# A change to a kernel

A Trainium2 kernel in raw Bass. Each change is traced through the code before it is run; then its result is given, and at the end why.

## The inputs

From the reference program:

~~~python
kernel_name = 'mk_prb_d1_jaxref_r8_18a394'
~~~

The reference program's inputs, by name, type and shape:

~~~text
L0_attn_x: float32 [8, 512, 128]
L0_attn_c_attn_w: float32 [384, 128]
L0_attn_c_attn_b: float32 [384]
L0_attn_q2l_w: float32 [32, 8]
L0_attn_q2l_b: float32 [32]
L0_attn_kv2l_w: float32 [32, 8]
L0_attn_kv2l_b: float32 [32]
L0_attn_l2o_w: float32 [8, 32]
L0_attn_l2o_b: float32 [8]
L0_attn_wqk_w: float32 [32, 32]
L0_attn_wqk_b: float32 [32]
L0_attn_cproj_w: float32 [128, 128]
L0_attn_cproj_b: float32 [128]
L0_ffn_router_w: float32 [7, 128]
L0_ffn_routing_bias: float32 [7]
L0_ffn_sw1: float32 [352, 128]
L0_ffn_sw2: float32 [128, 352]
L0_ffn_sw3: float32 [352, 128]
L0_ffn_ew1: float32 [7, 352, 128]
L0_ffn_ew2: float32 [7, 128, 352]
L0_ffn_ew3: float32 [7, 352, 128]
~~~

## The kernel

This version passes the check below. Parts that the changes do not touch are left out, as marked.

~~~python
import numpy as np
import concourse.bass as bass
from concourse import mybir
from contextlib import ExitStack
F32 = mybir.dt.float32
F32R = mybir.dt.float32r
BF16 = mybir.dt.bfloat16
I32 = mybir.dt.int32
U32 = mybir.dt.uint32
ALU = mybir.AluOpType
ACT = mybir.ActivationFunctionType
AX = mybir.AxisListType
B, T, C = 8, 512, 128
H = 16
HD = C // H
L = 32
I = 352
E = 7
P = 128
N = B * T
NT = N // P
HG = P // L
G_PER_PAIR = H // HG
PAIRS = B // 2
PT = 2 * T
QT = T // P
STEPS = PAIRS * H
GROUPS = STEPS // HG
SLOTS = 5
SBANKS = 3
KROWS = 3 * L
SROWS = KROWS + 2
# ... lines 33 to 36 left out
PW = [T - P * j for j in range(QT)]
PCOLS = T + P
IC = [P, P, I - 2 * P]
TC = 512
TT = TC // P
CHUNKS = N // TC
CW = C + 2
YRING = 4
ETILES = NT + E - 1
ETABLE = ETILES + 2
MASKED = -3.0e38
SCALE = float(L) ** -0.5
FIRST, LAST = -11, STEPS + 2
# ... lines 50 to 60 left out
def packed(table, width, **parts):
    out = np.zeros((P, width), np.float32)
    for name, where in table.items():
        part = np.asarray(parts[name], np.float32)
        out[:, where] = part.reshape(P, -1)
    return out
def key_tile(b, slot):
    return slot if b == 0 else QT - 1 - slot
def prob_at(b, j):
    return (j if b == 0 else QT - 1 - j), (0 if 2 * PW[j] < PCOLS else PCOLS - PW[j])
# ... lines 71 to 99 left out
def build(nc, d, out):
    ctx = ExitStack()
    with ctx:
# ... lines 103 to 106 left out
        bank = [ctx.enter_context(nc.psum_tensor(f"bank{i}", [P, 512], F32)) for i in range(8)]
# ... lines 108 to 115 left out
        with attn_stack:
# ... lines 117 to 120 left out
            wl2 = sb("wl2", [KROWS, 4, P], F32R)
# ... lines 122 to 125 left out
def prologue(nc, d, bank, sem, early, tile_expert, wout, wl2, v_all, late, latent, sorted_x, out):
    tmp = ExitStack()
    with tmp:
# ... lines 129 to 139 left out
        wl2_raw = sb("wl2_raw", [KROWS, 4, P], F32)
# ... lines 141 to 167 left out
        before, cnt, nt_e, end_e, off_e = (sb(name, [P, E], F32) for name in ("before", "cnt", "nt_e", "end_e",
                                                                             "off_e"))
# ... lines 170 to 208 left out
        XT, VB, HB, QB, SY, FB = bank[0:2], bank[2:4], bank[0:4], bank[4:6], bank[6], bank[7]
        X3 = d["x"].rearrange("(t p) c -> p t c", p=P)
        with nc.Block() as block:
# ... lines 212 to 340 left out
            def _(pe):
# ... lines 342 to 348 left out
                def values(i):
                    for j in groups_of(i):
# ... lines 351 to 353 left out
                        for k, t in enumerate(VGROUPS[j]):
                            w = VC * 2 * HD
                            last = nc.tensor.matmul(VB[j % 2][:, w * k:w * (k + 1)], xnT[:, P * t:P * (t + 1)], wvr,
                                                    start=True, stop=True, skip_group_check=True)
                        last.then_inc(v_ready, 1)
                def fold_heads():
                    pe.wait_ge(fold_in, 16)
                    for g in range(G_PER_PAIR):
                        last = nc.tensor.matmul(FB[:, 0:C], oproj[:, g, :], kvT[:, g, :], start=(g == 0),
                                                stop=(g == G_PER_PAIR - 1), skip_group_check=True)
                    last.then_inc(m1_ready, 1)
                def fold_bias():
                    pe.wait_ge(m1_copied, 1)
                    for g in range(G_PER_PAIR):
                        last = nc.tensor.matmul(FB[:, C:C + 1], oproj[:, g, :], kvb, start=(g == 0),
                                                stop=(g == G_PER_PAIR - 1), skip_group_check=True)
                    last.then_inc(o_ready, 1)
# ... lines 371 to 399 left out
                def shared_hidden(c):
                    for k in range(3):
# ... lines 402 to 404 left out
                        for half in range(2):
                            cols = slice(half * I + P * k, half * I + P * k + IC[k])
                            last = split_product(HB[2 * (u % 2) + half][0:IC[k], :], w13sH[:, cols], w13sL[:, cols],
                                                 xcH[:, c % 2, :], xcL[:, c % 2, :])
                        last.then_inc(sh_ready, 1)
                def shared_out(c):
# ... lines 411 to 413 left out
                    for t in range(TT):
                        for k in range(3):
                            last = nc.tensor.matmul(SY[:, C * t:C * (t + 1)], hT[0:IC[k], c % 2, k, P * t:P * (t + 1)],
                                                    w2s[0:IC[k], k, :], start=(k == 0), stop=(k == 2),
                                                    skip_group_check=True)
                    last.then_inc(so_ready, 1)
# ... lines 420 to 441 left out
            def _(dve):
                def norm_stats(i):
                    dve.wait_ge(x_in[i], 16)
                    for t in range(TT * i, TT * (i + 1)):
                        last = nc.vector.bn_stats(stats[:, t, :], x[:, t, :])
                    last.then_inc(stats_ready, 1)
                    dve.wait_ge(stats_ready, i + 1)
                    for t in range(TT * i, TT * (i + 1)):
                        last = nc.vector.bn_aggr(mv[:, t, :], stats[:, t, :])
                    last.then_inc(mean_ready, 1)
# ... lines 452 to 464 left out
                    dve.wait_ge(o_spread, 1)
                    nc.vector.tensor_scalar(o_rep[:], ones, o_col[:, 0:1], None, ALU.mult).then_inc(o_spread, 1)
                def fold_out():
                    dve.wait_ge(wout_ready, 1)
                    nc.vector.tensor_copy(wout[:], FB[:, 2 * C:3 * C]).then_inc(wout_copied, 1)
                def fold_const():
                    dve.wait_ge(const_ready, 1)
                    nc.vector.tensor_tensor(const_row[:], FB[:, 3 * C:4 * C], cproj_b, ALU.add
                                            ).then_inc(const_copied, 1)
                FOLDS = {4: fold_heads, 5: fold_bias, 6: fold_out, 7: fold_const}
                for i in range(CHUNKS):
                    norm_stats(i)
                    if i:
                        inverse(i - 1)
                    if i in FOLDS:
                        FOLDS[i]()
                inverse(CHUNKS - 1)
                dve.wait_ge(wq_high, 1)
                nc.vector.tensor_tensor(wq1L[:].rearrange("p k c -> p (k c)"), wq1,
                                        wq1H[:].rearrange("p k c -> p (k c)").bitcast(F32), ALU.subtract
                                        ).then_inc(wq_low, 1)
                dve.wait_ge(wl_high, 1)
                nc.vector.tensor_tensor(wl2[L:2 * L, :, :], wl2_raw[L:2 * L, :, :], wl2[L:2 * L, :, :].bitcast(F32),
                                        ALU.subtract).then_inc(wl_low, 1)
                chained = [0]
                def chain(ins):
                    chained[0] += 1
                    ins.then_inc(routed, 1)
                    dve.wait_ge(routed, chained[0])
                def clip_logits():
                    dve.wait_ge(v_copied, len(VGROUPS))
# ... lines 496 to 506 stand in the diff
                    chain(nc.vector.tensor_reduce(ms[:], oh[:].rearrange("p e t -> p t e"), AX.X, ALU.max))
                    nc.vector.tensor_tensor(oh[:], oh[:], ms[:].unsqueeze(1).to_broadcast([P, E, NT]),
                                            ALU.is_equal).then_inc(onehot_ready, 1)
                def expert_weights():
                    chain(nc.vector.tensor_scalar(pm[:], pm[:], 1e-8, 1.0, ALU.max, ALU.min))
                    chain(nc.vector.tensor_scalar(small[:], pm[:], 0.5, 1e-8, ALU.add, ALU.add))
                    chain(nc.vector.tensor_scalar(small[:], small[:], 0.5, 2.0, ALU.max, ALU.min))
                    chain(nc.vector.reciprocal(small[:], small[:]))
                    chain(nc.vector.tensor_scalar(w_shared[:], small[:], 0.5, None, ALU.mult))
                    dve.wait_ge(xn_ready, NT)
                    chain(nc.vector.tensor_tensor(xn[:, :, C], small[:], pm[:], ALU.mult))
                    dve.sem_inc(weights_set, 1)
                def count_tokens():
                    dve.wait_ge(prefix_ready, 1)
                    chain(nc.vector.tensor_copy(tot[:].rearrange("p e t -> p (e t)"), FB[:, 2 * P:2 * P + E * NT]))
                    chain(nc.vector.tensor_tensor_scan(cum[:].rearrange("p e t -> p (e t)"),
                                                       tot[:].rearrange("p e t -> p (e t)"),
                                                       tot[:].rearrange("p e t -> p (e t)"), 0.0, ALU.add, ALU.bypass))
                    nc.vector.memset(before[:, 0:1], 0.0)
                    chain(nc.vector.tensor_copy(before[:, 1:E], cum[:, 0:E - 1, NT - 1]))
                    chain(nc.vector.tensor_tensor(cnt[:], cum[:, :, NT - 1], before[:], ALU.subtract))
                    chain(nc.vector.tensor_tensor(lg[:], cnt[:].unsqueeze(2).to_broadcast([P, E, NT]),
                                                  thresh.unsqueeze(1).to_broadcast([P, E, NT]), ALU.is_gt))
                    chain(nc.vector.tensor_reduce(nt_e[:], lg[:], AX.X, ALU.add))
                    chain(nc.vector.tensor_tensor_scan(end_e[:], nt_e[:], nt_e[:], 0.0, ALU.add, ALU.bypass))
                    chain(nc.vector.tensor_tensor(ge[:], tileno.unsqueeze(2).to_broadcast([P, ETABLE, E]),
                                                  end_e[:].unsqueeze(1).to_broadcast([P, ETABLE, E]), ALU.is_ge))
                    chain(nc.vector.tensor_reduce(te[:], ge[:], AX.X, ALU.add))
                    chain(nc.vector.tensor_scalar(tile_expert[:], te[:], float(E - 1), None, ALU.min))
                def token_slots():
                    chain(nc.vector.tensor_tensor(off_e[:], end_e[:], nt_e[:], ALU.subtract))
# ... lines 538 to 547 left out
                    dve.sem_inc(pos_ready, 1)
                def low(c):
                    dve.wait_ge(xc_high, c + 1)
                    nc.vector.tensor_tensor(xcL[:, c % 2, :], xnT[:, TC * c:TC * (c + 1)],
                                            xcH[:, c % 2, :].bitcast(F32), ALU.subtract).then_inc(xc_low, 1)
                def latent_low(c):
                    for k in range(2):
                        dve.wait_ge(qk_high, 2 * c + k + 1)
                        nc.vector.scalar_tensor_tensor(qkL[:, c % 2, k, :], QB[k][:], b1[:, k:k + 1],
                                                       qkH[:, c % 2, k, :].bitcast(F32), ALU.add, ALU.subtract
                                                       ).then_inc(qk_low, 1)
                def shared_gate(c):
                    for k in range(3):
                        u = 3 * c + k
                        dve.wait_ge(sh_silu, u + 1)
                        if c >= 2:
                            dve.wait_ge(so_ready, c - 1)
                        nc.vector.tensor_tensor(hT[0:IC[k], c % 2, k, :], h1[0:IC[k], u % 2, :],
                                                HB[2 * (u % 2) + 1][0:IC[k], :], ALU.mult).then_inc(sh_gate, 1)
                def shared_add(c):
                    dve.wait_ge(so_ready, c + 1)
                    dve.wait_ge(x_const, c + 1)
                    for t in range(TT * c, TT * (c + 1)):
                        last = nc.vector.scalar_tensor_tensor(x[:, t, :], SY[:, C * (t % TT):C * (t % TT + 1)],
                                                              w_shared[:, t:t + 1], x[:, t, :], ALU.mult, ALU.add)
                    last.then_inc(so_added, 1)
                low(0)
                clip_logits()
                for c in range(CHUNKS):
                    if c + 1 < CHUNKS:
                        low(c + 1)
# ... lines 579 to 591 stand in the diff
    KQ = sb("KQ", [P, 2, SLOTS, PT], F32R)
    KH, KL, QH, QL = range(4)
    tk1 = sb("tk1", [P, PT], F32)
    tk2 = sb("tk2", [P, PT], F32)
    tq1 = sb("tq1", [P, PT], F32)
    tq2 = sb("tq2", [P, PT], F32)
    stk = sb("stk", [KROWS, 2, 2, PT], F32R)
    prob = sb("prob", [P, 2, QT, PCOLS], F32)
    ysb = sb("ysb", [P, T], F32)
    yn = sb("yn", [P, 2, 2 * QT, C], F32)
    yT = sb("yT", [C, QT * P], F32)
    xres = sb("xres", [P, 2 * QT, C], F32)
    scratch = sb("scratch", [P, 2, T], BF16)
    mx = sb("mx", [P, 2, 2 * QT], F32)
    mxT = sb("mxT", [2 * QT, 2, 2, P], F32R)
    rz = sb("rz", [P, 2 * QT, 2], F32)
    ident = early[:, EARLY["ident"]]
    cosr, sinr, mask = late[:, LATE["cosr"]], late[:, LATE["sinr"]], late[:, LATE["mask"]]
    sumsel, wqk, wqk_b, lat_b = (late[:, LATE["sumsel"]], late[:, LATE["wqk"]], late[:, LATE["wqk_b"]],
                                 late[:, LATE["lat_b"]])
    S = bank[0:SBANKS]
    ST = bank[SBANKS:SBANKS + 2]
    Y, PA, M = bank[5], bank[6], bank[7]
    MXT = M[0:2 * QT, 0:P]
    y_clear, ones_set = sem("y_clear"), sem("ones_set")
    stk_in = [sem(f"stk_in{i}") for i in range(2)]
    pa_ready, pa_used = sem("pa_ready"), sem("pa_used")
    k_added, q_added, kh_ready, kl_ready = sem("k_added"), sem("q_added"), sem("kh_ready"), sem("kl_ready")
    wq_ready, qh_ready, qf_ready, ql_ready = sem("wq_ready"), sem("qh_ready"), sem("qf_ready"), sem("ql_ready")
    filled = [sem(f"filled{i}") for i in range(SLOTS)]
    mx_in = [sem(f"mx_in{i}") for i in range(2)]
    s_ready, s_max = sem("s_ready"), sem("s_max")
    mxT_ready, mxT_high, mxT_copied = sem("mxT_ready"), sem("mxT_high"), sem("mxT_copied")
    st_ready, exp_done, cut_done, pv_done = sem("st_ready"), sem("exp_done"), sem("cut_done"), sem("pv_done")
    y_copied, z_ready, rz_ready, z_used = sem("y_copied"), sem("z_ready"), sem("rz_ready"), sem("z_used")
# ... lines 627 to 639 left out
    def turn_part(n):
        pair, part = (n - 18) // H, (n - 18) % H
        return (pair, part // 2) if 0 <= pair < PAIRS - 1 and part in (0, 2) else (None, None)
    def out_part(n):
        return turn_part(n - 1)
    def row_sums(n):
        return (n - 3) // 2 if n % 2 == 1 and 3 <= n <= STEPS + 1 else None
    with nc.Block() as block:
        @block.sync
        def _(sp):
            def load_latents(G):
                pair, g = G // G_PER_PAIR, G % G_PER_PAIR
                if G >= 2:
                    sp.wait_ge(pa_ready, 8 * (G - 1))
                for r, hl in enumerate((0, 0, 1)):
                    sp.dma_start(stk[L * r:L * (r + 1), G % 2, :, :].bitcast(F32),
                                 latent[hl, :, L * g:L * (g + 1), PT * pair:PT * (pair + 1)].rearrange("k i n -> i k n")
                                 ).then_inc(stk_in[G % 2], 16)
            load_latents(0)
            for n in range(FIRST, LAST):
                G, part = chunk(n)
                m = n + 4
                if 0 <= m < STEPS:
                    g, h, slot = m // HG, m % HG, m % SLOTS
# ... lines 664 to 667 left out
                    if m >= SLOTS:
                        sp.wait_ge(st_ready, 8 * (m - SLOTS) + 8)
                    rows = slice(L * h, L * (h + 1))
                    for r, parts in enumerate((slice(KH, QH + 1, 2), slice(KH, QL + 1, 3), slice(KL, QH + 1))):
                        sp.dma_start(KQ[L * r:L * (r + 1), :, slot, :].bitcast(F32),
                                     dkq[rows, parts, g % 2, :].bitcast(F32)).then_inc(filled[slot], 16)
                m = n + 1
                if 0 <= m < STEPS:
                    sp.wait_ge(mxT_copied, m + 1)
                    for hl in range(2):
                        sp.dma_start(KQ[KROWS + hl:KROWS + hl + 1, 1, m % SLOTS, :].bitcast(F32),
                                     mxT[:, m % 2, hl, :].bitcast(F32)).then_inc(mx_in[m % 2], 16)
                if part == 0 and live(G + 1):
                    load_latents(G + 1)
                if n % H == 6 and 0 <= n - H < STEPS:
                    pair = n // H - 1
                    sp.wait_ge(o_added, 2 * pair + 2)
                    sp.dma_start(out[PT * pair:PT * (pair + 1), :].rearrange("(t p) c -> p t c", p=P),
                                 xres[:]).then_inc(mixed_out, 16)
                if n % H == 7 and 0 <= n < STEPS:
                    pair = n // H
                    if pair:
                        sp.wait_ge(mixed_out, 16 * pair)
                    sp.dma_start(xres[:], out[PT * pair:PT * (pair + 1), :].rearrange("(t p) c -> p t c", p=P)
                                 ).then_inc(xres_in, 16)
            for m in range(STEPS - HG, STEPS):
                sp.wait_ge(filled[m % SLOTS], 48 * (m // SLOTS + 1))
            sp.dma_start(w13, d["w13"]).then_inc(w13_in, 16)
            for half in range(2):
                sp.wait_ge(o_added, 2 * (PAIRS - 1) + half + 1)
                rows = slice(PT * (PAIRS - 1) + T * half, PT * (PAIRS - 1) + T * (half + 1))
                sp.dma_start(out[rows, :].rearrange("(t p) c -> p t c", p=P),
                             xres[:, QT * half:QT * (half + 1), :]).then_inc(mixed_out, 16)
        @block.gpsimd
        def _(pool):
            nc.gpsimd.memset(KQ[KROWS:P, 0, :, :].bitcast(F32), -1.0).then_inc(ones_set, 1)
# ... lines 704 to 724 left out
            def work(n, slot):
                G, part = chunk(n)
                if (part, slot) in WORK:
                    op, back, f = WORK[part, slot]
                    if live(G - back):
                        op(G - back, f)
            for n in range(FIRST, LAST):
                work(n, -1)
                for slot in range(QT):
                    if 0 <= n < STEPS:
                        pool.wait_ge(exp_done, 8 * n + 2 * slot + 2)
                        step = min(PW[slot], PCOLS - PW[slot])
                        diag = prob[:, n % 2, slot, 0:2 * step].rearrange("p (b k) -> p b k", b=2)[:, :, 0:P]
                        nc.gpsimd.affine_select(out=diag, in_=diag, compare_op=ALU.is_ge, fill=0.0, base=0,
                                                pattern=[[0, 2], [1, P]], channel_multiplier=-1
                                                ).then_inc(cut_done, 1)
                    work(n, slot)
        @block.scalar
        def _(act):
            def high_k(G, f):
                half = slice(T * f, T * (f + 1))
                act.wait_ge(k_added, 2 * G + f + 1)
                if G >= 2 and f == 0:
                    for m in range(HG * (G - 2), HG * (G - 1)):
                        act.wait_ge(filled[m % SLOTS], 48 * (m // SLOTS + 1))
                nc.scalar.copy(dkq[:, KH, G % 2, half], tk1[:, half]).then_inc(kh_ready, 1)
            for n in range(FIRST, LAST):
                G, part = chunk(n)
                wG, wf = latent_product(n)
                for i in range(8):
                    if 0 <= n < STEPS:
                        if i == 0 and n >= 2:
                            act.wait_ge(pv_done, n - 1)
                        b = i % 2
                        j = key_tile(b, i // 2)
                        cell, at = prob_at(b, j)
                        act.wait_ge(st_ready, 8 * n + i + 1)
                        lo, q0 = P * j, min(P * j, T - 2 * P)
                        nc.scalar.activation(prob[:, n % 2, cell, at:at + PW[j]], ST[i % 2][:, lo - q0:T - q0],
                                             ACT.Exp, scale=SCALE).then_inc(exp_done, 1)
                    m = n + 1
                    if i == 1 and 0 <= m < STEPS:
                        act.wait_ge(mxT_ready, m + 1)
# ... lines 768 to 776 stand in the diff
                    pair, f = turn_part(n)
                    if i == 3 and pair is not None:
                        act.wait_ge(ynT_ready, 2 * pair + f + 1)
                        if 2 * pair + f:
                            act.wait_ge(out_ready, 2 * pair + f)
                        nc.scalar.copy(yT[:], M[:]).then_inc(ynT_copied, 1)
                    if part == 3 and i in (1, 5) and live(G):
                        high_k(G, i // 4)
                    if wG is not None and i == 5:
                        half = slice(T * wf, T * (wf + 1))
                        act.wait_ge(wq_ready, 2 * wG + wf + 1)
                        nc.scalar.activation(dkq[:, QH, wG % 2, half], M[:], ACT.Identity, bias=wqk_b
                                             ).then_inc(qh_ready, 1)
                    if wG is not None and i == 6:
                        half = slice(T * wf, T * (wf + 1))
                        nc.scalar.activation(tq2[:, half], M[:], ACT.Identity, bias=wqk_b).then_inc(qf_ready, 1)
            for half in range(2):
                act.wait_ge(ynT_ready, 2 * (PAIRS - 1) + half + 1)
                if half == 0:
                    act.wait_ge(out_ready, 2 * (PAIRS - 1))
                    act.wait_ge(kl_ready, 2 * GROUPS)
                nc.scalar.copy((yT, tk1)[half][:, 0:T], (PA, ST[0])[half][:]).then_inc(ynT_copied, 1)
        @block.tensor
        def _(pe):
            issued = {"mx": 0, "z": 0, "yt": 0, "o": 0, "wq": 0}
            def m_free():
                for key, s in (("mx", mxT_copied), ("z", z_used), ("yt", ynT_copied), ("o", o_added),
# ... lines 804 to 829 stand in the diff
                use = 8 * G + 2 * part + ab
                if part == 0 and ab == 0:
                    pe.wait_ge(stk_in[G % 2], 48 * (G // 2 + 1))
                if use:
                    pe.wait_ge(pa_used, use)
                nc.tensor.matmul(PA[:], wl2[:, kd, :], stk[:, G % 2, 1 - part // 2, T * f:T * (f + 1)], start=True,
                                 stop=True).then_inc(pa_ready, 1)
# ... lines 837 to 842 stand in the diff
                            q0 = min(P * j, T - 2 * P)
                            k = 8 * n + 2 * slot + b
                            if n == 0 and slot == 0 and b == 0:
                                pe.wait_ge(ones_set, 1)
                            if slot == 0 and b == 0:
                                pe.wait_ge(mx_in[n % 2], 32 * (n // 2 + 1))
                            if k >= 2:
                                pe.wait_ge(exp_done, k - 1)
                            nc.tensor.matmul(ST[b][:, 0:T - q0],
# ... lines 852 to 871 stand in the diff
                        m_free()
# ... lines 873 to 879 stand in the diff
                        for t in range(QT):
                            last = nc.tensor.transpose(M[:, P * t:P * (t + 1)], yn[:, pair % 2, QT * f + t, :], ident)
                        last.then_inc(ynT_ready, 1)
                        issued["yt"] += 1
                    pair, f = out_part(n)
                    if slot == 1 and pair is not None:
                        m_free()
                        for t in range(QT):
                            last = nc.tensor.matmul(M[:, C * t:C * (t + 1)], yT[:, P * t:P * (t + 1)], wout[:],
                                                    start=True, stop=True, skip_group_check=True)
                        last.then_inc(out_ready, 1)
                        issued["o"] += 1
                    wG, wf = latent_product(n)
                    if slot == 2 and wG is not None:
                        pe.wait_ge(q_added, 2 * wG + wf + 1)
                        m_free()
                        nc.tensor.matmul(M[:], wqk, tq1[:, T * wf:T * (wf + 1)], start=True, stop=True
                                         ).then_inc(wq_ready, 1)
                        issued["wq"] += 1
                    pair = row_sums(n)
                    if slot == 2 and pair is not None:
                        pe.wait_ge(y_copied, pair + 1)
                        m_free()
                        Z = M[:, 0:2 * YW * QT].rearrange("p (b q c) -> p q b c", b=2, q=QT)
                        for q in range(QT):
                            last = nc.tensor.matmul(Z[:, q], ysb[:, P * q:P * (q + 1)],
                                                    sumsel.rearrange("p (b c) -> p b c", b=2), start=True, stop=True,
# ... lines 907 to 914 stand in the diff
            pe.wait_ge(s_max, 8 * STEPS)
            for half in range(2):
                for t in range(QT):
                    last = nc.tensor.transpose((PA, ST[0])[half][:, P * t:P * (t + 1)],
                                               yn[:, (PAIRS - 1) % 2, QT * half + t, :], ident)
                last.then_inc(ynT_ready, 1)
            for half in range(2):
                pe.wait_ge(ynT_copied, 2 * (PAIRS - 1) + half + 1)
                for t in range(QT):
                    last = nc.tensor.matmul(S[half][:, C * t:C * (t + 1)], (yT, tk1)[half][:, P * t:P * (t + 1)],
                                            wout[:], start=True, stop=True, skip_group_check=True)
                last.then_inc(out_ready, 1)
        @block.vector
        def _(dve):
            nc.vector.memset(Y[:], 0.0).then_inc(y_clear, 1)
            def rope(G, part, ab):
                f = part % 2
                half = slice(T * f, T * (f + 1))
                t1, t2 = ((tk1, tk2), (tq1, tq2))[part // 2]
                kd = 2 - 2 * (part // 2) + ab
                if G and part // 2 == 0 and ab == 0:
                    dve.wait_ge(kl_ready, 2 * (G - 1) + f + 1)
                if G and part // 2 == 1 and ab == 0:
                    dve.wait_ge(wq_ready, 2 * (G - 1) + f + 1)
                    dve.wait_ge(ql_ready, 2 * (G - 1) + f + 1)
                dve.wait_ge(pa_ready, 8 * G + 2 * part + ab + 1)
                nc.vector.scalar_tensor_tensor((t1, t2)[ab][:, half], PA[:], lat_b[:, kd:kd + 1], (cosr, sinr)[ab],
                                               ALU.add, ALU.mult).then_inc(pa_used, 1)
            for n in range(FIRST, LAST):
                G, part = chunk(n)
                for i in range(8):
                    if 0 <= n + 2 < STEPS:
                        m = n + 2
                        b = i % 2
                        q = QT - 1 - key_tile(b, i // 2)
                        w = P * (q + 1)
                        k = 8 * m + i
                        dve.wait_ge(s_ready, k + 1)
                        if k >= 2:
                            dve.wait_ge(s_max, k - 1)
                        if i == 0 and m >= 2:
                            dve.wait_ge(mxT_ready, m - 1)
                        nc.vector.tensor_tensor_reduce(scratch[:, i % 2, 0:w], S[k % SBANKS][:, 0:w], mask[:, T - w:T],
                                                       1.0, MASKED, ALU.add, ALU.max,
                                                       mx[:, m % 2, QT * b + q:QT * b + q + 1]
                                                       ).then_inc(s_max, 1)
                    m = n + 1
                    if i == 1 and 0 <= m < STEPS:
# ... lines 963 to 965 left out
                    pair, f = out_part(n)
                    if i == 3 and pair is not None:
                        dve.wait_ge(out_ready, 2 * pair + f + 1)
                        dve.wait_ge(xres_in, 16 * (pair + 1))
                        rows = xres[:, QT * f:QT * (f + 1), :].rearrange("p t c -> p (t c)")
                        nc.vector.tensor_tensor(rows, rows, M[:], ALU.add).then_inc(o_added, 1)
                    if i in (5, 7) and live(G):
                        rope(G, part, i // 7)
                    pair = row_sums(n)
                    if i == 7 and pair is not None:
                        Z = M[:, 0:2 * YW * QT].rearrange("p (t h c) -> p t h c", t=2 * QT, h=2)
                        dve.wait_ge(z_ready, pair + 1)
                        nc.vector.reciprocal(rz[:], Z[:, :, :, HD]).then_inc(rz_ready, 1)
                        dve.wait_ge(rz_ready, pair + 1)
                        batches, head = 2 * pair // H, 2 * pair % H
# ... lines 981 to 983 left out
                        nc.vector.tensor_tensor(o, Z[:, :, :, 0:HD], rz[:].unsqueeze(3).to_broadcast([P, 2 * QT, 2, HD]),
                                                ALU.mult).then_inc(z_used, 1)
            dve.wait_ge(xres_in, 16 * PAIRS)
            for half in range(2):
                dve.wait_ge(out_ready, 2 * (PAIRS - 1) + half + 1)
                rows = xres[:, QT * half:QT * (half + 1), :].rearrange("p t c -> p (t c)")
                nc.vector.tensor_tensor(rows, rows, S[half][:], ALU.add).then_inc(o_added, 1)
def experts(nc, d, bank, sem, early, w13, w13_in, mixed_out, tile_expert, sorted_x, out):
    tmp = ExitStack()
    with tmp:
# ... lines 994 to 996 left out
        xs = sb("xs", [P, ETABLE, CW], F32)
        token = sb("token", [P, ETILES], U32)
        w13H = sb("w13H", [C, E, 2 * I], F32R)
        w13L = sb("w13L", [C, E, 2 * I], F32R)
        xsH = sb("xsH", [C, 2, P], F32R)
        xsL = sb("xsL", [C, 2, P], F32R)
        g1 = sb("g1", [P, 2, I], F32)
        gg = sb("gg", [P, 2, I], F32)
        gT = sb("gT", [P, 2, 3, P], F32)
        ye = sb("ye", [P, YRING, C], F32)
        ident = early[:, EARLY["ident"]]
        XL = 5
        XW = ETABLE // XL
        xs_in, w2_in = [sem(f"xs_in{i}") for i in range(XL)], sem("w2_in")
        w_high, w_low = sem("w_high"), [sem("w_low_dve"), sem("w_low_pool")]
        xsT_ready, xs_high, xs_low = sem("xsT_ready"), sem("xs_high"), sem("xs_low")
        h_ready, silu_done, gate_done = sem("h_ready"), sem("silu_done"), sem("gate_done")
        gT_ready, gT_copied, y_ready, y_copied = (sem("gT_ready"), sem("gT_copied"), sem("ye_ready"),
                                                  sem("ye_copied"))
        tokens_ready = sem("tokens_ready")
        scattered = [sem(f"scattered{i}") for i in range(2)]
        XT, Y, GT = bank[4], bank[5], bank[6:8]
        ON_POOL = [e for e in range(E) if e % 3 == 2]
        ON_DVE = [e for e in range(E) if e % 3 != 2]
        xs_rows = sorted_x.rearrange("(t p) c -> p t c", p=P)
        with nc.Block() as block:
            @block.sync
            def _(sp):
                for i in range(XL):
                    sp.dma_start(xs[:, XW * i:XW * (i + 1), :], xs_rows[:, XW * i:XW * (i + 1), :]
                                 ).then_inc(xs_in[i], 16)
                    if i == 0:
                        sp.dma_start(w2[:], d["w2"]).then_inc(w2_in, 16)
            @block.gpsimd
            def _(pool):
                for e in ON_POOL:
# ... lines 1033 to 1041 stand in the diff
                    pool.indirect_dma_start(out, bass.IndirectOffsetOnAxis(token[:, t:t + 1], 0), ye[:, t % YRING, :],
                                            None, compute_op=ALU.add).then_inc(scattered[t % 2], 16)
                for i in range(2):
                    pool.wait_ge(scattered[i], 16 * (ETILES // 2))
            @block.scalar
            def _(act):
                def copy_xT(t):
                    act.wait_ge(xsT_ready, t + 1)
                    if t >= 2:
                        act.wait_ge(h_ready, t - 1)
                    nc.scalar.copy(xsH[:, t % 2, :], XT[:, P * (t % 2):P * (t % 2 + 1)]).then_inc(xs_high, 1)
                act.wait_ge(w13_in, 16)
                for e in range(E):
                    nc.scalar.copy(w13H[:, e, :], w13[:, e, :]).then_inc(w_high, 1)
                for t in range(2):
                    copy_xT(t)
                for t in range(ETILES + 2):
                    if t < ETILES:
                        act.wait_ge(h_ready, t + 1)
                        if t >= 2:
                            act.wait_ge(gate_done, t - 1)
                        nc.scalar.activation(g1[:, t % 2, :], bank[2 * (t % 2)][:, 0:I], ACT.Silu
                                             ).then_inc(silu_done, 1)
                    if t + 2 < ETILES:
                        copy_xT(t + 2)
                    if t >= 2:
                        u = t - 2
                        act.wait_ge(y_ready, u + 1)
                        if u >= YRING:
                            act.wait_ge(scattered[u % 2], 16 * ((u - YRING) // 2 + 1))
                        nc.scalar.activation(ye[:, u % YRING, :], Y[:, P * (u % 2):P * (u % 2 + 1)], ACT.Copy,
                                             scale=xs[:, u, C:C + 1]).then_inc(y_copied, 1)
            @block.tensor
            def _(pe):
# ... lines 1076 to 1079 left out
                def x_transpose(t):
                    if t % XW == 0:
                        pe.wait_ge(xs_in[t // XW], 16)
                    if t >= 1:
                        pe.wait_ge(xs_low, t)
                    nc.tensor.transpose(XT[:, P * (t % 2):P * (t % 2 + 1)], xs[:, t, 0:C], ident
# ... lines 1086 to 1091 left out
                for t in range(ETILES + 2):
                    if t < ETILES:
# ... lines 1094 to 1098 left out
                        for half in range(2):
                            cols = slice(I * half, I * (half + 1))
                            last = split_product(bank[2 * (t % 2) + half][:, 0:I], xsH[:, t % 2, :], xsL[:, t % 2, :],
                                                 w13H[:, bass.ds(e, 1), cols], w13L[:, bass.ds(e, 1), cols])
                        last.then_inc(h_ready, 1)
                    if t + 2 < ETILES:
                        x_transpose(t + 2)
                    if 1 <= t <= ETILES:
# ... lines 1107 to 1110 left out
                        for k in range(3):
                            last = nc.tensor.transpose(GT[u % 2][0:IC[k], P * k:P * (k + 1)],
                                                       gg[:, u % 2, P * k:P * k + IC[k]], ident)
                        last.then_inc(gT_ready, 1)
                    if t >= 2:
                        u = t - 2
                        if u == 0:
                            pe.wait_ge(w2_in, 16)
                        pe.wait_ge(gT_copied, u + 1)
                        if u >= 1:
                            pe.wait_ge(y_copied, u)
                        for k in range(3):
                            last = nc.tensor.matmul(Y[:, P * (u % 2):P * (u % 2 + 1)], gT[0:IC[k], u % 2, k, :],
                                                    w2[0:IC[k], bass.ds(e_of[u], 1), k, :], start=(k == 0),
                                                    stop=(k == 2), skip_group_check=True)
                        last.then_inc(y_ready, 1)
            @block.vector
            def _(dve):
                def low_xT(t):
                    dve.wait_ge(xs_high, t + 1)
                    if t >= 2:
                        dve.wait_ge(h_ready, t - 1)
                    nc.vector.tensor_tensor(xsL[:, t % 2, :], XT[:, P * (t % 2):P * (t % 2 + 1)],
                                            xsH[:, t % 2, :].bitcast(F32), ALU.subtract).then_inc(xs_low, 1)
                for e in ON_DVE:
                    dve.wait_ge(w_high, e + 1)
                    nc.vector.tensor_tensor(w13L[:, e, :], w13[:, e, :], w13H[:, e, :].bitcast(F32), ALU.subtract
                                            ).then_inc(w_low[0], 1)
                low_xT(0)
                low_xT(1)
                for t in range(ETILES + 1):
                    if t < ETILES:
                        dve.wait_ge(silu_done, t + 1)
                        if t >= 2:
# ... lines 1145 to 1154 stand in the diff
                        u = t - 1
                        dve.wait_ge(gT_ready, u + 1)
                        if u >= 2:
                            dve.wait_ge(y_ready, u - 1)
                        nc.vector.tensor_copy(gT[:, u % 2, 0:2, :].rearrange("p k t -> p (k t)"),
                                              GT[u % 2][:, 0:2 * P])
                        nc.vector.tensor_copy(gT[0:IC[2], u % 2, 2, :], GT[u % 2][0:IC[2], 2 * P:3 * P]
                                              ).then_inc(gT_copied, 1)
def block_diagonal(w, n):
    a, b = w.shape
    out = np.zeros((n * a, n * b), w.dtype)
    for h in range(n):
        out[h * a:(h + 1) * a, h * b:(h + 1) * b] = w
    return out
def kernel(L0_attn_x, L0_attn_c_attn_w, L0_attn_c_attn_b, L0_attn_q2l_w, L0_attn_q2l_b, L0_attn_kv2l_w,
           L0_attn_kv2l_b, L0_attn_l2o_w, L0_attn_l2o_b, L0_attn_wqk_w, L0_attn_wqk_b, L0_attn_cproj_w,
           L0_attn_cproj_b, L0_ffn_router_w, L0_ffn_routing_bias, L0_ffn_sw1, L0_ffn_sw2, L0_ffn_sw3, L0_ffn_ew1,
           L0_ffn_ew2, L0_ffn_ew3):
    import concourse.bacc as bacc
    from concourse.bass_utils import run_bass_kernel_spmd
    a = lambda z: np.asarray(z)
    swap = np.arange(L) ^ 1
    q2l, kv2l, l2o, wqk = a(L0_attn_q2l_w), a(L0_attn_kv2l_w), a(L0_attn_l2o_w), a(L0_attn_wqk_w)
    q2lb, kv2lb = a(L0_attn_q2l_b), a(L0_attn_kv2l_b)
    cw, cb = a(L0_attn_c_attn_w), a(L0_attn_c_attn_b)
    kinds = np.stack([block_diagonal(w.T, HG) for w in (q2l, q2l[swap], kv2l, kv2l[swap])], axis=1)
    kvT = block_diagonal(kv2l, H).reshape(G_PER_PAIR, P, C).transpose(1, 0, 2)
    oproj = block_diagonal(l2o.T, H).reshape(G_PER_PAIR, P, C).transpose(1, 0, 2)
    wvr = np.zeros((C, VC * 2 * HD), np.float32)
    wvr[:, 0:C] = cw[2 * C:].T
    wvr[:, C:C + E] = a(L0_ffn_router_w).T
# ... lines 1186 to 1219 left out
~~~

## The check

Each version is built for the chip and then run in the instruction-level simulator with its race detector on. The run must end, and the outputs must be finite and agree with the reference within bounds. A version can fail by a data race, a semaphore race, a deadlock, NaN or inf, wrong values, a read of memory that it has not written, or a refusal by the build. The simulator fills memory that was never written with NaN and refuses most reads of bytes that still belong to an earlier tile.

## Change 1, to the kernel above

~~~diff
--- before.py
+++ after.py
@@ -496,11 +496,12 @@
                     chain(nc.vector.tensor_tensor(lg[:], v_all[:, :, VC - 1, 0:E].rearrange("p t e -> p e t"),
                                                   router_b.unsqueeze(2).to_broadcast([P, E, NT]), ALU.add))
                     nc.vector.tensor_scalar(lg[:], lg[:], -50.0, 50.0, ALU.max, ALU.min).then_inc(l_clipped, 1)
-                def choose_expert():
+                def probabilities():
                     dve.wait_ge(neg_exp, 1)
                     chain(nc.vector.tensor_scalar(pr[:], pr[:], 1.0, None, ALU.add))
                     chain(nc.vector.reciprocal(pr[:], pr[:]))
                     chain(nc.vector.tensor_reduce(pm[:], pr[:].rearrange("p e t -> p t e"), AX.X, ALU.max))
+                def choose_expert():
                     chain(nc.vector.tensor_tensor(oh[:], pr[:], pm[:].unsqueeze(1).to_broadcast([P, E, NT]),
                                                   ALU.is_equal))
                     chain(nc.vector.tensor_tensor(oh[:], oh[:], rank.unsqueeze(2).to_broadcast([P, E, NT]), ALU.mult))
@@ -579,13 +580,15 @@
                     latent_low(c)
                     shared_gate(c)
                     if c == 0:
+                        probabilities()
+                    if c == 1:
                         choose_expert()
                         expert_weights()
                     if c:
                         shared_add(c - 1)
-                    if c == 1:
+                    if c == 2:
                         count_tokens()
-                    if c == 2:
+                    if c == 3:
                         token_slots()
                 shared_add(CHUNKS - 1)
 def attention(nc, d, bank, sem, sb, early, late, wout, wl2, v_all, dkq, w13, w13_in, mixed_out, latent, out):
@@ -768,9 +771,9 @@
                         if m >= 2:
                             act.wait_ge(mx_in[m % 2], 32 * (m // 2))
                         nc.scalar.copy(mxT[:, m % 2, 0, :], MXT).then_inc(mxT_high, 1)
-                    pair = row_sums(n)
-                    if i == 2 and pair is not None:
-                        act.wait_ge(pv_done, n - 1)
+                    pair = row_sums(n + 1)
+                    if i == 7 and pair is not None:
+                        act.wait_ge(pv_done, n)
                         if pair:
                             act.wait_ge(z_ready, pair)
                         nc.scalar.copy(ysb[:], Y[:]).then_inc(y_copied, 1)
@@ -804,26 +807,27 @@
                                ("wq", qf_ready)):
                     if issued[key]:
                         pe.wait_ge(s, issued[key])
-            def pv(m):
+            def pv(m, tiles, first, final):
                 pair, head = m // H, m % H
                 vs = v_all[:].rearrange("p t c w -> p t (c w)")
                 at = VP * (head // 2) + VW * (m % 2)
-                if m % 2 == 0:
+                if m % 2 == 0 and first:
                     if m:
                         pe.wait_ge(y_copied, m // 2)
                     else:
                         pe.wait_ge(y_clear, 1)
                 pe.wait_ge(cut_done, 4 * m + 4)
-                for j in range(QT):
+                for j in tiles:
                     for b in range(2):
                         q = 2 * b + (j in (1, 2))
                         c0 = T - PW[j]
                         cell, at_p = prob_at(b, j)
                         last = nc.tensor.matmul(Y[L * q:L * q + YW, c0:T], vs[:, 2 * QT * pair + QT * b + j, at:at + YW],
                                                 prob[:, m % 2, cell, at_p:at_p + PW[j]],
-                                                start=(j < 2 and m % 2 == 0), stop=(j >= 2 and m % 2 == 1),
+                                                start=(first and m % 2 == 0), stop=(final and m % 2 == 1),
                                                 skip_group_check=True)
-                last.then_inc(pv_done, 1)
+                if final:
+                    last.then_inc(pv_done, 1)
             def project(G, part, ab):
                 f = part % 2
                 kd = 2 - 2 * (part // 2) + ab
@@ -837,6 +841,20 @@
             for n in range(FIRST, LAST):
                 G, part = chunk(n)
                 for slot in range(QT):
+                    if 0 <= n + 2 < STEPS:
+                        m = n + 2
+                        for b in range(2):
+                            q = QT - 1 - key_tile(b, slot)
+                            w = max(P * (q + 1), 2 * P)
+                            k = 8 * m + 2 * slot + b
+                            if slot == 0 and b == 0:
+                                pe.wait_ge(filled[m % SLOTS], 48 * (m // SLOTS + 1))
+                            if k >= SBANKS:
+                                pe.wait_ge(s_max, k - SBANKS + 1)
+                            nc.tensor.matmul(S[k % SBANKS][:, 0:w],
+                                             KQ[0:KROWS, 1, m % SLOTS, T * b + P * q:T * b + P * (q + 1)],
+                                             KQ[0:KROWS, 0, m % SLOTS, T * b:T * b + w],
+                                             start=True, stop=True).then_inc(s_ready, 1)
                     if 0 <= n < STEPS:
                         for b in range(2):
                             j = key_tile(b, slot)
@@ -852,20 +870,6 @@
                                              KQ[0:SROWS, 0, n % SLOTS, T * b + P * j:T * b + P * (j + 1)],
                                              KQ[0:SROWS, 1, n % SLOTS, T * b + q0:T * (b + 1)],
                                              start=True, stop=True).then_inc(st_ready, 1)
-                    if 0 <= n + 2 < STEPS:
-                        m = n + 2
-                        for b in range(2):
-                            q = QT - 1 - key_tile(b, slot)
-                            w = max(P * (q + 1), 2 * P)
-                            k = 8 * m + 2 * slot + b
-                            if slot == 0 and b == 0:
-                                pe.wait_ge(filled[m % SLOTS], 48 * (m // SLOTS + 1))
-                            if k >= SBANKS:
-                                pe.wait_ge(s_max, k - SBANKS + 1)
-                            nc.tensor.matmul(S[k % SBANKS][:, 0:w],
-                                             KQ[0:KROWS, 1, m % SLOTS, T * b + P * q:T * b + P * (q + 1)],
-                                             KQ[0:KROWS, 0, m % SLOTS, T * b:T * b + w],
-                                             start=True, stop=True).then_inc(s_ready, 1)
                     m = n + 1
                     if slot == 0 and 0 <= m < STEPS:
                         pe.wait_ge(s_max, 8 * m + 8)
@@ -873,7 +877,7 @@
                         nc.tensor.transpose(MXT, mx[:, m % 2, :], ident).then_inc(mxT_ready, 1)
                         issued["mx"] += 1
                     if slot in (1, 3) and live(G):
-                        project(G, part, slot // 2)
+                        project(G, part, (1, 3).index(slot))
                     pair, f = turn_part(n)
                     if slot == 1 and pair is not None:
                         m_free()
@@ -907,8 +911,10 @@
                                                     skip_group_check=True)
                         last.then_inc(z_ready, 1)
                         issued["z"] += 1
+                    if slot == 1 and 0 <= n - 1 < STEPS:
+                        pv(n - 1, (2, 3), True, False)
                     if slot == 3 and 0 <= n - 1 < STEPS:
-                        pv(n - 1)
+                        pv(n - 1, (0, 1), False, True)
             pe.wait_ge(z_used, STEPS // 2)
             pe.wait_ge(pa_used, 8 * GROUPS)
             pe.wait_ge(exp_done, 8 * STEPS)
@@ -1033,9 +1039,9 @@
                     pool.wait_ge(w_high, e + 1)
                     nc.gpsimd.tensor_tensor(w13L[:, e, :], w13[:, e, :], w13H[:, e, :].bitcast(F32), ALU.subtract
                                             ).then_inc(w_low[1], 1)
-                pool.wait_ge(tokens_ready, 1)
                 pool.wait_ge(mixed_out, 16 * (PAIRS + 1))
                 for t in range(ETILES):
+                    pool.wait_ge(tokens_ready, t // XW + 1)
                     pool.wait_ge(y_copied, t + 1)
                     if t >= 2:
                         pool.wait_ge(scattered[t % 2], 16 * (t // 2))
@@ -1145,10 +1151,10 @@
                             dve.wait_ge(gT_ready, t - 1)
                         nc.vector.tensor_tensor(gg[:, t % 2, :], g1[:, t % 2, :], bank[2 * (t % 2) + 1][:, 0:I],
                                                 ALU.mult).then_inc(gate_done, 1)
-                    if t == 0:
-                        for i in range(XL):
-                            dve.wait_ge(xs_in[i], 16)
-                        nc.vector.tensor_copy(token[:], xs[:, 0:ETILES, C + 1]).then_inc(tokens_ready, 1)
+                    if t % XW == 0:
+                        last = min(t + XW, ETILES)
+                        dve.wait_ge(xs_in[t // XW], 16)
+                        nc.vector.tensor_copy(token[:, t:last], xs[:, t:last, C + 1]).then_inc(tokens_ready, 1)
                     if t + 2 < ETILES:
                         low_xT(t + 2)
                     if t:
~~~

### Trace

1. Hunks in order.
 a. Prologue DVE: `choose_expert` is split; `probabilities` (pr, pm) stays at c == 0.
 b. `choose_expert` and `expert_weights` move to c == 1, `count_tokens` to 2, `token_slots` to 3. Semaphores: `routed`, `onehot_ready`, `weights_set`, `prefix_ready`, `pos_ready`.
 c. ACT: the Y to `ysb` copy moves from odd n, i == 2 to even n, i == 7, with `pv_done` at n.
 d. PE: `pv` is cut into tiles (2, 3) at slot 1 and (0, 1) at slot 3; start and stop flags change on bank 5.
 e. PE: the S matmuls go in front of the ST matmuls (banks 0-2, 3-4).
 f. `project` gets `(1, 3).index(slot)`.
 g. Experts Pool: the `tokens_ready` wait goes into the loop.
 h. Experts DVE: `token` is filled in pieces of XW.

2. Does the split lose a wait or a value (a)? `dve.wait_ge(neg_exp, 1)` is kept before the first use of pr. The last line of `probabilities` is a chained reduce into pm, and `chain` waits for `routed` to reach its own count. `choose_expert` then reads pr and pm, and nothing printed writes either between c = 0 and c = 1. `expert_weights` overwrites pm in place, after the reads of pm in a chained instruction. Those values hold.

3. Does `shared_add(0)` read `w_shared` too early (b)? At c == 1 the order is `choose_expert`, `expert_weights`, then `if c: shared_add(c - 1)`. The write to `w_shared` is chained. At c == 2, `count_tokens` overwrites `lg`, whose printed reader, the exponential, is behind `neg_exp`. CHUNKS = 4096/512 = 8, so c == 3 exists. Closed by the order of the ifs.

4. Can the later `onehot_ready` deadlock with PE? DVE now reaches it after `latent_low(1)` and `shared_gate(1)`, which need PE's chunk-1 products through `qk_high` and `sh_silu`. If PE waited for `onehot_ready` before issuing chunk 1, a cycle would exist. PE's chunk loop and prefix sit in lines left out. If the prefix follows `shared_hidden(1)`, nothing DVE needs before the one-hot is behind it. Users of `weights_set` and `pos_ready` on other queues are also left out. This stays open; no printed line gives a cycle.

5. Do the new start flags keep Y right (d)? PW = [512, 384, 256, 128]. For b = 0: j = 2 gives q = 1, columns 256:512; j = 3 gives q = 0, columns 384:512. Then j = 0 gives q = 0, columns 0:512, and j = 1 gives q = 1, columns 128:512. For b = 1 the quadrants are 2 and 3. Each quadrant gets exactly one `start` when m is even, from its narrower tile.

6. What happens to the columns the narrow tile misses? The Trainium skill's PSUM page says a first matmul clears the bits of its whole bank on the quadrants it writes, and a later matmul without the flag overwrites where the bit is clear and adds where it is set. So j = 0 overwrites 0:384 and adds on 384:512; j = 1 overwrites 128:256 and adds on 256:512. Old heads' sums cannot leak in. Odd m has no start and adds everywhere. Columns 0:128 of odd quadrants are written by no tile and keep the `memset(Y[:], 0.0)`, whose `y_clear` is waited at m = 0 under `first`. The sums are the same set of terms.

7. Are Y's and prob's waits still placed before use? At m = 0 (n = 1, slot 1) PE waits `y_clear`; at m = 2 (n = 3, slot 1) `y_copied` ≥ 1. Both calls wait `cut_done` 4m + 4, so all eight exponentials and four cuts of m precede either half. `pv_done` rises only on the final half, after both, and the TensorE page has matmuls completing in program order. ACT rewrites prob[:, n % 2] after `pv_done` n - 1, which is pv(n - 2) whole.

8. Does the moved copy take the right pair (c)? n = 2: `row_sums(3)` = 0, wait `pv_done` 2, that is heads 0 and 1, the second ending at PE n = 2 slot 3. n = 4: pair 1, `pv_done` 4, and `z_ready` 1 from PE n = 3 slot 2 guards `ysb`. Last: STEPS = 4·16 = 64, n = 64 lies within LAST = 66, pair 31, `pv_done` 64. PE's Z for it is at n = 65. PE's next Y write, m = n, waits `y_copied` n/2, which is this very copy, so bank 5 is never shared.

9. Can ACT at i == 7 and PE lock up? ACT n = 2 i = 7 needs PE n = 2 slot 3. PE there needs `exp_done` at most 8n + 6, S's `s_max`, `pa_used` from DVE i = 5, and `cut_done` 4n. All of ACT's i = 5 and 6 work for M precedes its new wait. PE n = 3 slot 1 needs the copy, and the copy needs nothing of n = 3. No loop.

10. The `cut_done` 4n wait now stands at slot 1, ahead of PE's slot 2 and 3 work of step n. Could Pool, before its cut of step n - 1 slot 3, wait for those? The cut itself waits `exp_done` 8(n - 1) + 8, available from PE n - 1. Pool's `WORK` entries are left out, so only that much can be said; an entry of step n - 1 would have to want a product of PE's step n slot 2 or later.

11. S before ST (e): k = 8(n + 2) + 2·slot + b, waiting `s_max` k - 2. Slot 0, b = 1 needs DVE up to i = 6 of step n - 1; slot 3, b = 1 needs i = 4 of step n. DVE's waits before those include: at i = 3 `out_ready` (PE slot 1), at i = 5 and i = 7 of n - 1 `pa_ready` (PE slots 1 and 3 of n - 1), at i = 7 of n - 1 `z_ready` (PE slot 2 of n - 1). At i = 1 the omitted lines use ACT's high part, whose `mxT_ready` is PE slot 0. ACT's exponentials 0 and 1 need ST slot 0, also earlier than slot 2's S. Slot 1, b = 1 needs i = 0 of step n only, before that i = 1 work. No cycle. Bank reuse holds, since k - 3 has been reduced. KQ slot reload waits `st_ready` of the whole step, issued two steps after its S reads.

12. `(1, 3).index(slot)` gives 0 and 1, as `slot // 2` did. Nothing changes.

13. Token pieces (g, h): ETILES = 38, ETABLE = 40, XW = 8. DVE copies at t = 0, 8, 16, 24, 32 with last = 8, 16, 24, 32, 38; t = 38 is no multiple of 8. Five increments from one engine. Pool at t = 0 wants 1, at t = 8 wants 2, at t = 37 wants 5. Column t is therefore written before its offset is read, each piece after its own `xs_in`.

14. Is a later reader of xs relying on DVE's former five waits? ACT's `xs[:, u, C:C + 1]` follows `y_ready` u + 1, downstream of `pe.wait_ge(xs_in[t // XW], 16)`. DVE t = 8 needs no Pool progress beyond what ACT's ring already orders: ACT u = 4 wants the scatter of tile 0, which wants `tokens_ready` 1 from t = 0. Closed.

15. Weighing: no printed line fails. The riskiest new access is the unflagged j = 0 and j = 1 accumulation over columns the narrower tiles skipped; `start=(first and m % 2 == 0)` closes it, through the per-quadrant clear. The remaining risk is a hang from PE's unseen prefix position, with a smaller one in Pool's unseen `WORK`. The forecast is that the version passes.

Verdict before the run: it passes the check (chance of passing: 77 in 100).

### Result

The version passed the check. It also gave the right result on a Trainium2 chip.

## Why change 1 passed

A near version failed with a data race:

~~~text
PsumBankConflict: PSUM bank conflict (core 0): Activation READ(bank5) and the earlier PE WRITE(bank5) both use PSUM bank 5, partitions 0-31, and nothing orders them: the earlier instruction is PE instruction #480 and engine Activation is only synchronized with PE instructions through #478.
Prior Instruction I-4564 :  PE Matmult wait:S[cut_done]>=8 out=[dt.float32@bank5_set:[[512, 18], [1, 512]]] in=[dt.float32@prob_set+2688:[[5120, 128], [1, 512]], dt.float32@v_all_set+9:[[7776, 128], [1, 18]]] start_tensor_calc=False stop_tensor_calc=False tile_size=(128, 32) tile_position=(0, 0) 
[cut]
~~~

From that version to this one:

~~~diff
--- before.py
+++ after.py
@@ -808,9 +808,9 @@
                     if issued[key]:
                         pe.wait_ge(s, issued[key])
-            def pv(m, tiles):
+            def pv(m, tiles, first, final):
                 pair, head = m // H, m % H
                 vs = v_all[:].rearrange("p t c w -> p t (c w)")
                 at = VP * (head // 2) + VW * (m % 2)
-                if m % 2 == 0 and 0 in tiles:
+                if m % 2 == 0 and first:
                     if m:
                         pe.wait_ge(y_copied, m // 2)
@@ -825,7 +825,7 @@
                         last = nc.tensor.matmul(Y[L * q:L * q + YW, c0:T], vs[:, 2 * QT * pair + QT * b + j, at:at + YW],
                                                 prob[:, m % 2, cell, at_p:at_p + PW[j]],
-                                                start=(j < 2 and m % 2 == 0), stop=(j >= 2 and m % 2 == 1),
+                                                start=(first and m % 2 == 0), stop=(final and m % 2 == 1),
                                                 skip_group_check=True)
-                if QT - 1 in tiles:
+                if final:
                     last.then_inc(pv_done, 1)
             def project(G, part, ab):
@@ -913,7 +913,7 @@
                         issued["z"] += 1
                     if slot == 1 and 0 <= n - 1 < STEPS:
-                        pv(n - 1, (2, 3))
+                        pv(n - 1, (2, 3), True, False)
                     if slot == 3 and 0 <= n - 1 < STEPS:
-                        pv(n - 1, (0, 1))
+                        pv(n - 1, (0, 1), False, True)
             pe.wait_ge(z_used, STEPS // 2)
             pe.wait_ge(pa_used, 8 * GROUPS)
~~~

The easiest place to break was the hand-over of PSUM bank 5 from PE to the ACT copy `nc.scalar.copy(ysb[:], Y[:])`. A head's products are now issued as tiles (2, 3) and later (0, 1), so `pv_done` must rise only after the second group. `if final: last.then_inc(pv_done, 1)` with `pv(n - 1, (0, 1), False, True)` does that, and ACT waits `pv_done` at n.

The near version used `if QT - 1 in tiles:`, which fires after (2, 3). Its message names a 512-column matmul waiting `cut_done` 8, reading prob at 2688 = 2560 + 128: head 1, b = 0, j = 0, the first product of the second group. ACT was ordered only through #478, likely the slot-3 ST product it had waited for before `Exp`, with `project` between.

Deciding rule: the PSUM skill page forbids two engines on one bank and quadrant without an order; the message applies it.

The near version also kept `j < 2` for `start` and `0 in tiles` for the `y_copied` wait. By the code, the late start would overwrite sums of tiles 2 and 3; the late start for head 0 is issued before the product in the message, but the message does not report this effect. Here `first` opens each quadrant with its narrower tile, and the page's bit rule makes the wider tile overwrite skipped columns and add elsewhere.

The trace in hindsight. The forecast was right. Steps 5 to 8 decided it: start flags, skipped columns, `y_copied`, and `pv_done` only on the final half, all recounted correctly.

Step 3 is false in "whose printed reader, the exponential": the printed reads of `lg` are the `tensor_scalar` of `clip_logits` and the `nt_e` reduce in `count_tokens`; the exponential is not printed, so its order behind `neg_exp` was assumed.

Steps 4 and 10 rested on left-out lines, PE's chunk loop and Pool's `WORK`. The passing run settles both doubts: no deadlock arose. Step 15 named the flags as the riskiest access; the near version's message shows the completion signal as the first fault reported.

To carry over. When an accumulation is split into two groups issued in a new order, check that the start flag and the buffer-free wait sit on the group issued first and the done increment on the one issued last, not on tile indices that meant first and last in the old order.
